# A change to a kernel

A Trainium2 kernel in Tile for eight cores. Each change is traced through the code before it is run; then its result is given, and at the end why.

## The inputs

From the reference program:

~~~python
kernel_name = 'mk_adj_resnorm_d2_adj_r2_6adcec'
_drawn_inputs = setup_float32
def setup_float32(seed: int=0):
    np.random.seed(seed)
    _w = jnp.asarray
    def _rec_inputs():
        import jax
        import jax.numpy as jnp
        _gk = jax.random.key(0)
        x = -0.0002928 + 1 * jax.random.normal(jax.random.fold_in(_gk, 1), (8192, 128), jnp.float32)
        _a = jax.random.bernoulli(jax.random.fold_in(_gk, 2), 0.000488281, (8192, 8192))
        _a = jnp.logical_or(_a, jnp.eye(8192, dtype=bool))
        _af = _a.astype(jnp.float32)
        _af = _af * jax.random.uniform(jax.random.fold_in(_gk, 3), (8192, 8192), jnp.float32, 0.05, 6.10351e-05)
        adj = _af
        return (x, adj)
    x, adj = _rec_inputs()
    def _L0_gnn_setup():
        import jax, jax.numpy as jnp
        import numpy as np
        N_NODES = 8192
        D_FEAT = 128
        key = jax.random.key(0)
        k1, k2, k3, k4 = jax.random.split(key, 4)
        X = jax.random.normal(k1, (N_NODES, D_FEAT), dtype=jnp.float32)
        A_hat = jax.random.uniform(k2, (N_NODES, N_NODES), dtype=jnp.float32) / N_NODES
        w = jax.random.uniform(k3, (N_NODES,), dtype=jnp.float32)
        W_agg = jax.random.normal(k4, (D_FEAT, D_FEAT), dtype=jnp.float32) / np.sqrt(D_FEAT)
        return {'X': X, 'A_hat': A_hat, 'w': w, 'W_agg': W_agg}
    _L0_gnn_all = _L0_gnn_setup()
    _L0_gnn_in = {k: v for k, v in _L0_gnn_all.items() if k in ('w', 'W_agg')}
    del _L0_gnn_all
    def _L1_gnn_setup():
        import jax, jax.numpy as jnp
        import numpy as np
        N = 8192
        F_IN = 128
        F_OUT = 128
        EPS = 0.0001
        key = jax.random.key(0)
        k1, k2, k3 = jax.random.split(key, 3)
        features = jax.random.normal(k1, (N, F_IN), dtype=jnp.float32)
        adj = jax.random.uniform(k2, (N, N), dtype=jnp.float32)
        limit = float(np.sqrt(6.0 / (F_IN + F_OUT)))
        weight = jax.random.uniform(k3, (F_IN, F_OUT), dtype=jnp.float32, minval=-limit, maxval=limit)
        return {'features': features, 'adj': adj, 'weight': weight}
    _L1_gnn_all = _L1_gnn_setup()
    _L1_gnn_in = {k: v for k, v in _L1_gnn_all.items() if k in ('weight',)}
    del _L1_gnn_all
    return {'x': x, 'adj': adj, 'L0_gnn_w': _L0_gnn_in['w'], 'L0_gnn_W_agg': _L0_gnn_in['W_agg'], 'L1_gnn_weight': _L1_gnn_in['weight']}
def setup_float32(seed=0):
    import zlib
    import numpy as np
    out = dict(_drawn_inputs(seed))
    spreads = {}
    factors = {}
    for name, (base, spread) in spreads.items():
        noise = np.random.default_rng([zlib.crc32(name.encode()), seed]).standard_normal(out[name].shape)
        drawn = base * np.exp(spread * noise) if base else spread * noise
        out[name] = jnp.asarray(drawn.astype(out[name].dtype))
    for name, factor in factors.items():
        out[name] = (out[name] * factor).astype(out[name].dtype)
    return out
def setup_inputs():
    return {k: jnp.asarray(v).astype(jnp.bfloat16) for k, v in setup_float32(0).items()}
~~~

## The kernel

This version passes the check below.

~~~python
from contextlib import ExitStack
import concourse.bass as bass
from concourse import mybir
from concourse.libnrt import PhysicalAddress, get_dma_mask_from_physical, logical_to_physical_core_id
F32 = mybir.dt.float32
BF16 = mybir.dt.bfloat16
ACTF = mybir.ActivationFunctionType
ALU = mybir.AluOpType
ENG = mybir.EngineType
NB = 4
NK = 8
NR = 8
P = 128
NSTAGE = 7
SPLIT = 48
XG = ((0, 2), (2, 5), (5, 8))
NG = len(XG)
NF = 2
ARRIVED = 3 * 16 + 4 * 8
def input_shard_spec():
    return {
        "adj": (("core_a", "core_b", "hbm"), None),
        "x": (("core_a", "core_b", "hbm"), None),
        "L0_gnn_w": (("core_a", "core_b", "hbm"),),
    }
class Plan:
    def __init__(self, ahead):
        self.tasks = {}
        self.ahead = ahead
    def add(self, name, eng, dur, deps=(), prio=0, lat=0.0, emit=None):
        self.tasks[name] = dict(eng=eng, dur=dur, deps=list(deps), prio=prio, lat=lat, emit=emit, n=len(self.tasks))
    def order(self):
        done, start, free = {}, {}, {}
        left = dict(self.tasks)
        while left:
            best = {}
            for name, t in left.items():
                if any(d not in done for d in t["deps"]):
                    continue
                ready = max([done[d] for d in t["deps"]], default=0.0)
                if t["eng"] == "dma" and t["prio"] and next(n for n in left if left[n]["eng"] == "dma" and left[n]["prio"]) != name:
                    continue
                best.setdefault(t["eng"], []).append((ready, name))
            pick = None
            for eng, c in best.items():
                f = free.get(eng, 0.0)
                s = max(f, min(r for r, _ in c))
                seen = s
                if eng in self.ahead:
                    urgent = [(left[n]["prio"], max(f, r)) for r, n in c if left[n]["prio"] <= 0 and r <= s + self.ahead[eng]]
                    if urgent:
                        seen = s = min(urgent)[1]
                    else:
                        seen = s + self.ahead[eng]
                name = min((n for r, n in c if r <= s), key=lambda n: (left[n]["prio"], left[n]["n"]))
                if pick is None or (seen, left[name]["n"]) < pick[:2]:
                    pick = (seen, left[name]["n"], name, s)
            name, s = pick[2:]
            t = left.pop(name)
            start[name] = s
            free[t["eng"]] = s + t["dur"]
            done[name] = s + t["dur"] + t["lat"]
        return sorted(start, key=lambda n: (start[n], self.tasks[n]["n"])), start
def kernel(tc, ins, outs):
    nc = tc.nc
    x, adj, wv, W0, W1 = (ins[k] for k in ("x", "adj", "L0_gnn_w", "L0_gnn_W_agg", "L1_gnn_weight"))
    out = outs[0]
    x_k = x[:, :].rearrange("(p e) d -> p (e d)", p=P, e=NK)
    w_k = wv[:].rearrange("(p e) -> p e", p=P, e=NK)
    a_k = adj[:, :].rearrange("(qq ii e) (r q c) -> e qq q ii r c", qq=4, ii=32, e=NK, r=NR, q=4, c=256)
    o_k = out[:, :].rearrange("(r p e) d -> p r e d", r=NR, p=P, e=NK)
    with ExitStack() as es:
        const = es.enter_context(tc.tile_pool(name="const", bufs=1))
        stage = es.enter_context(tc.tile_pool(name="stage", bufs=NSTAGE))
        work = es.enter_context(tc.tile_pool(name="work", bufs=2))
        ps0 = es.enter_context(tc.tile_pool(name="ps0", bufs=2, space=bass.MemoryType.PSUM))
        ps1 = es.enter_context(tc.tile_pool(name="ps1", bufs=1, space=bass.MemoryType.PSUM))
        psw = es.enter_context(tc.tile_pool(name="psw", bufs=2, space=bass.MemoryType.PSUM))
        Xs = const.tile([P, NR, NK, P], BF16, name="Xs")
        Xf = Xs[:].rearrange("p r e d -> p (r e d)")
        X1 = const.tile([P, NK, NR, P], BF16, name="X1")
        At = [const.tile([P, 32, 2, 4, 32], F32, name=f"At{b}") for b in range(NB)]
        w0 = const.tile([P, P], BF16, name="w0")
        w1 = const.tile([P, P], BF16, name="w1")
        w1l = const.tile([P, P], BF16, name="w1l")
        w1e = const.tile([P, P + 1], BF16, name="w1e")
        xo = const.tile([P, NK, P], BF16, name="xo")
        wl = const.tile([P, NK], BF16, name="wl")
        sg = const.tile([P, NK], F32, name="sg")
        sc = const.tile([P, NK], F32, name="sc")
        sel = const.tile([P, 1], F32, name="sel")
        eps = const.tile([P, 1], F32, name="eps")
        dmy = const.tile([P, 1], F32, name="dmy")
        wrm = const.tile([P, 4 * P], BF16, name="wrm")
        x1o = const.tile([P, NK, P], BF16, name="x1o")
        snd = [const.tile([P, P], BF16, name=f"snd{k}") for k in range(NK)]
        ones = const.tile([P, P], F32, name="ones")
        part = const.tile([P, 2, 4], F32, name="part")
        rows = const.tile([P, 4, 32], F32, name="rows")
        diag = const.tile([P, 32], F32, name="diag")
        inv = const.tile([P, P], F32, name="inv")
        xe = const.tile([P, P], F32, name="xe")
        hc = const.tile([P, P], BF16, name="hc")
        osd = [const.tile([P, 2, P], BF16, name=f"osd{b}") for b in range(NB)]
        yp = [const.tile([P, P], BF16, name=f"yp{n}") for n in range(2)]
        acc1 = [ps1.tile([P, 2, P], F32, name=f"acc1_{k}") for k in range(NB)]
        nc.vector.memset(eps[:], 1e-5)
        nc.vector.memset(wrm[:], 0.0)
        nc.gpsimd.memset(ones[:], 1.0)
        for y in yp:
            nc.gpsimd.memset(y[:], 1.0)
        for k in range(NK):
            nc.gpsimd.memset(snd[k][:, P - 1:P], 1.0)
        nc.gpsimd.iota(sel[:], pattern=[[0, 1]], base=-(P - 1), channel_multiplier=1, allow_small_or_imprecise_dtypes=True)
        cc = es.enter_context(tc.collective(
            replica_groups=[list(range(8))], shared_outs=[X1[:], Xs[:]], sems=2 * NK + 1 + NG))
        es.enter_context(tc.manual_schedule(engines={ENG.PE, ENG.DVE, ENG.Activation, ENG.Pool}))
        def consts():
            nc.scalar.activation(sg[:], wl[:], ACTF.Sigmoid)
            nc.scalar.activation(dmy[:], eps[:], ACTF.Abs_reciprocal_sqrt)
            nc.vector.tensor_scalar(sc[:], sg[:], -1.0, 2.0, op0=ALU.mult, op1=ALU.add)
        def late_consts():
            nc.gpsimd.dma_start(out=w1[:], in_=W1[:, :])
            nc.gpsimd.dma_start(out=w1l[:], in_=W1[P - 1:P, :].broadcast_to([P, P]))
            nc.gpsimd.tensor_sub(w1e[:, :P], w1[:], w1l[:])
            nc.gpsimd.tensor_scalar(w1e[:, P:], sel[:], 0.0, None, op0=ALU.is_equal)
            nc.gpsimd.iota(rows[:], pattern=[[-32, 4], [-1, 32]], base=0, channel_multiplier=1, allow_small_or_imprecise_dtypes=True)
            nc.gpsimd.tensor_scalar(rows[:], rows[:], 0.0, None, op0=ALU.is_equal)
            nc.gpsimd.tensor_add(rows[:, :2], rows[:, :2], rows[:, 2:])
            nc.gpsimd.tensor_add(diag[:], rows[:, 0], rows[:, 1])
        def moving(b):
            return At[b][:].rearrange("p t c a i -> p t (c a i)").bitcast(BF16).rearrange("p t (i two) -> p t i two", two=2)
        T = {}
        def everywhere(sends):
            for arm in tc.SwitchCoreId([ENG.Pool]):
                me = arm.logical % NR
                for slot, src, sem in sends:
                    sides = {}
                    for r in range(NR):
                        phys = logical_to_physical_core_id(arm.logical - me + r, arm.node_id_4)
                        pa = PhysicalAddress.from_phys(phys, node_id=arm.node_id_4)
                        mask = get_dma_mask_from_physical(arm.pa.phys, phys)
                        sides.setdefault(mask, []).append(bass.Dst(slot(me)) if r == me else bass.Dst(
                            slot(me), rid=pa.rid, pnc=pa.pnc, write_sem=sem.sem))
                    for mask in sorted(sides):
                        cc.remote_dma_fused([bass.RemoteDMATransfer(
                            srcs=[bass.Src(src)], dsts=sides[mask], dma_engine_mask=mask)])
        def gather_x():
            xf = xo[:].rearrange("p e d -> p (e d)")
            nc.sync.dma_start(out=xf, in_=x_k)
            everywhere([(lambda me, e0=e0, e1=e1: Xf[:, (me * NK + e0) * P:(me * NK + e1) * P],
                         xf[:, e0 * P:e1 * P], cc.sems[2 * NK + 1 + g]) for g, (e0, e1) in enumerate(XG)])
            for g, (e0, e1) in enumerate(XG):
                cc.wait_inc(cc.sems[2 * NK + 1 + g], ARRIVED, acquire=[Xs[:, :, e0:e1]])
            nc.gpsimd.dma_start(out=wl[:], in_=w_k)
            nc.gpsimd.dma_start(out=w0[:], in_=W0[:, :])
        def load_a(k, qq):
            st = T["st", k, qq] = stage.tile([P, NR, 256], BF16, name="st")
            for q in range(4):
                nc.sync.dma_start(out=st[32 * q:32 * q + 32], in_=a_k[k, qq, q])
        def transpose(k, qq, h):
            nc.vector.transpose(
                At[k // 2][:, 16 * h:16 * h + 16, k % 2, qq].rearrange("p (r b) i -> p r b i", b=NB),
                T["st", k, qq][:, 4 * h:4 * h + 4].rearrange("p r c -> p (r c)").bitcast(F32).rearrange(
                    "p (r jj b) -> p r b jj", r=4, b=NB))
        def l0(k, h, steps):
            if ("acc", k) not in T:
                T["acc", k] = ps0.tile([P, 8, 64], F32, name="acc0")
            acc = T["acc", k]
            Ab = moving(k // 2)
            c0 = (k % 2) * P + 64 * h
            for r, e in steps:
                nc.tensor.matmul(acc[:, h], Xs[:, r, e], Ab[:, r * 4 + e // 2, c0:c0 + 64, e % 2],
                                 start=(r == 0 and e == 0 and h == 0),
                                 stop=(r == NR - 1 and e == NK - 1), skip_group_check=True)
        def copy0(k):
            y = T["y", k] = work.tile([P, P], BF16, name="y0")
            nc.scalar.copy(y[:], T["acc", k][:, 0:2].rearrange("p h i -> p (h i)"))
        def mmz0(k):
            z = T["z", k] = psw.tile([P, 4 * P], F32, name="z")
            nc.tensor.matmul(z[:, :P], T["y", k][:], w0[:], start=True, stop=True)
        def relu0(k):
            t = T["t", k] = work.tile([P, P], F32, name="t0")
            nc.scalar.activation(t[:], T["z", k][:, :P], ACTF.Relu, scale=sg[:, k:k + 1])
        def stats(h, key, p0=0, p1=P):
            tag = str(key[0])
            st = work.tile([P, 6], F32, name=f"bs{tag}")
            mv = work.tile([P, 2], F32, name=f"mv{tag}")
            nc.vector.bn_stats(st[p0:p1], h[p0:p1])
            nc.vector.bn_aggr(mv[p0:p1], st[p0:p1])
            T[key] = [h, mv]
        def root(key, p0=0, p1=P):
            rs = work.tile([P, 1], F32, name=f"rs{key[0]}")
            nc.scalar.activation(rs[p0:p1], T[key][1][p0:p1, 1:2], ACTF.Abs_reciprocal_sqrt, bias=eps[p0:p1])
            T[key].append(rs)
        def normal(eng, dst, w, key, p0=0, p1=P):
            h, mv, rs = T[key]
            eng.tensor_scalar(dst, h[p0:p1, :w], mv[p0:p1, 0:1], rs[p0:p1], op0=ALU.subtract, op1=ALU.mult)
        def ln0(k):
            h_ = work.tile([P, P], F32, name="h0")
            nc.vector.scalar_tensor_tensor(h_[:], xo[:, k], sc[:, k:k + 1], T["t", k][:], op0=ALU.mult, op1=ALU.add)
            stats(h_, (0, k))
        def exch(k):
            h_, mv, rs = T[0, k]
            if k < NF:
                everywhere([(lambda me: X1[:, k, me], snd[k][:], cc.sems[k])])
                inc = ARRIVED
            else:
                inc = cc.remote_dma_broadcast_einops(X1[:, k], snd[k][:], remote_sem=cc.sems[k], repeat="R p d -> S p R d")
            nc.gpsimd.tensor_scalar(x1o[:, k], h_[:], mv[:, 0:1], rs[:], op0=ALU.subtract, op1=ALU.mult)
            if k == NK - 1:
                nc.gpsimd.tensor_scalar(xe[:], x1o[:, k], 1e-4, None, op0=ALU.add)
            cc.wait_inc(cc.sems[k], inc, acquire=[X1[:, k]])
        A = lambda n, h: (n, acc1[n][:, h])
        pieces = [(i, 0, P, A(i % 4, i // 4)) for i in range(NK - 1)]
        pieces += [(NK - 1, SPLIT, P, A(3, 1)), (NK - 1, 0, SPLIT, A(1, 0))]
        NI = len(pieces)
        started = set()
        def columns(n):
            _, p0, p1, _ = pieces[n]
            return [(a, a + 64) for a in (0, 64)] if p1 - p0 == P else [(p0, p1)]
        def l1(k, n, a, z):
            i, p0, p1, (bank, acc) = pieces[n]
            Ab = moving(i // 2)
            c0 = (i % 2) * P
            bank = (bank, n == NI - 1)
            for r in range(NR):
                nc.tensor.matmul(acc[:, a:z], X1[:, k, r], Ab[:, r * 4 + k // 2, c0 + a:c0 + z, k % 2],
                                 start=bank not in started, stop=k == NK - 1 and r == NR - 1, skip_group_check=True)
                started.add(bank)
        def rowsum(qq, h):
            st = T["st", NK - 1, qq][:, 4 * h:4 * h + 4]
            nc.scalar.activation(st, st, ACTF.Copy, accum_out=part[:, h, qq:qq + 1])
        def spread():
            nc.gpsimd.tensor_add(part[:, 0], part[:, 0], part[:, 1])
            nc.gpsimd.tensor_tensor(rows[:], diag[:].unsqueeze(1).to_broadcast([P, 4, 32]),
                                    part[:, 0].unsqueeze(2).to_broadcast([P, 4, 32]), op=ALU.mult)
        def total():
            T["sum"] = ps0.tile([P, 8, 64], F32, name="acc0")
            nc.tensor.matmul(T["sum"][:, 0:2].rearrange("p h i -> p (h i)"), ones[:],
                             rows[:].rearrange("p q i -> p (q i)"), start=True, stop=True)
        def invert():
            nc.vector.reciprocal(inv[:], T["sum"][:, 0:2].rearrange("p h i -> p (h i)"))
        def scale1(n):
            _, p0, p1, (_, acc) = pieces[n]
            y = T["y1", n] = yp[n - NI]
            nc.vector.tensor_tensor(y[:, p0:p1], acc[:, p0:p1], inv[:, p0:p1], op=ALU.mult)
        def last1(n):
            p1 = pieces[n][2]
            h_ = work.tile([P, P], F32, name="h1")
            nc.vector.scalar_tensor_tensor(h_[:p1], T["z1", n][:p1, :P], 0.0, xe[:p1], op0=ALU.max, op1=ALU.add)
            stats(h_, (1, n), 0, p1)
        def centre(n):
            p1 = pieces[n][2]
            h, mv = T[1, n][:2]
            nc.vector.tensor_scalar(hc[:p1], h[:p1], mv[:p1, 0:1], None, op0=ALU.subtract)
        def finish(n, dst):
            p1 = pieces[n][2]
            nc.vector.tensor_scalar(dst, hc[:p1], T[1, n][2][:p1], None, op0=ALU.mult)
        def copy1(n):
            _, p0, p1, (_, acc) = pieces[n]
            y = T["y1", n] = work.tile([P, P], BF16, name="y1")
            nc.scalar.copy(y[:, p0:p1], acc[:, p0:p1])
        def mmz1(n):
            z = T["z1", n] = psw.tile([P, 4 * P], F32, name="z")
            nc.tensor.matmul(z[:, :P + 1], T["y1", n][:], w1e[:], start=True, stop=True)
        def recip1(n):
            p0, p1 = 0, pieces[n][2]
            rr = T["rr", n] = work.tile([P, 1], F32, name="rr")
            nc.vector.reciprocal(rr[p0:p1], T["z1", n][p0:p1, P:P + 1])
        def relu1(n):
            p0, p1 = 0, pieces[n][2]
            t = T["t1", n] = work.tile([P, P], F32, name="t1")
            z, rr = T["z1", n], T["rr", n]
            nc.scalar.activation(t[p0:p1], z[p0:p1, :P], ACTF.Relu, scale=rr[p0:p1])
        def ln1(n):
            i, p0, p1 = pieces[n][0], 0, pieces[n][2]
            h_ = work.tile([P, P], F32, name="h1")
            nc.vector.scalar_tensor_tensor(h_[p0:p1], T["t1", n][p0:p1], 1e-4, x1o[p0:p1, i], op0=ALU.add, op1=ALU.add)
            stats(h_, (1, n), p0, p1)
        def store(n):
            i, p0, p1, _ = pieces[n]
            b, c = i // 2, i % 2
            if b < NB - 1:
                if c == 0:
                    return
                Ost = Xf[:, 2048 * b:2048 * b + 2048].rearrange("p (r c d) -> p r c d", r=NR, c=2)
                inc = cc.remote_dma_broadcast_einops(Ost, osd[b][:], remote_sem=cc.sems[NK + n], repeat="R p c d -> S p R c d")
                cc.wait_inc(cc.sems[NK + n], inc, acquire=[Ost])
                nc.sync.dma_start(out=o_k[:, :, 2 * b:2 * b + 2].rearrange("p r e d -> p r (e d)"),
                                  in_=Ost.rearrange("p r c d -> p r (c d)"))
                return
            Ost = Xf[:, 2048 * b:2048 * b + 2048].rearrange("p (r c d) -> p r c d", r=NR, c=2)
            mine = Ost[p0:p1, :, c]
            inc = cc.remote_dma_broadcast_einops(mine, osd[b][p0:p1, c], remote_sem=cc.sems[NK + n], repeat="R p d -> S p R d")
            cc.wait_inc(cc.sems[NK + n], inc, acquire=[mine])
            if c == 1:
                for a, z in ((p0, p0 + 32), (p0 + 32, p1)):
                    nc.sync.dma_start(out=o_k[a:z, :, 2 * b:2 * b + 2].rearrange("p r e d -> p r (e d)"),
                                      in_=Ost[a:z].rearrange("p r c d -> p r (c d)"))
        def warm(n):
            for _ in range(n):
                nc.tensor.matmul(acc1[3][:].rearrange("p a i -> p (a i)"), wrm[:, :P], wrm[:, :2 * P], start=True, stop=True)
        gather_x()
        warm(52)
        pl = Plan({"dve": 0.45, "pe": 0.05, "act": 1.0})
        halves = [(k, qq) for k in range(NK) for qq in range(4)]
        loads = [("A", n) for n in range(32)]
        small = {}
        pl.add("start", "dma", 1.15 + 0.76)
        for g, (e0, e1) in enumerate(XG):
            pl.add(("X", g), "p2p", (4.5 if g == 0 else 0.0) + 1.2 * (e1 - e0))
        pl.add("own", "own", 3.5)
        for g in range(NG):
            pl.add(("S", g), "dma", 0.2 * (XG[g][1] - XG[g][0]), ["own"])
        for ld in loads:
            deps = [("T", ld[1] - NSTAGE, 1)] if ld[0] == "A" and ld[1] >= NSTAGE else []
            for q in range(3):
                pl.add(ld + (q,), "dma", 0.397 + small.get(ld, 0), deps, prio=1)
            emit = lambda kq=halves[ld[1]]: load_a(*kq)
            pl.add(ld, "dma", 0.397 + small.get(ld, 0), deps, prio=1, lat=1.0)
            pl.add(("I",) + ld, "sp", 0.1, deps, emit=emit)
        pl.add("C", "dve", 0.1, [("X", NG - 1)], emit=consts)
        pl.add("W", "pool", 2.0, [("x", 3)], emit=late_consts)
        for n, (k, qq) in enumerate(halves):
            for h in range(2):
                pl.add(("T", n, h), "dve", 0.61, [("A", n)], prio=1, lat=0.12, emit=lambda k=k, qq=qq, h=h: transpose(k, qq, h))
        for k in range(NK):
            for h in range(2):
                td = [("T", 4 * k + 2 * h + a, c) for c in range(2) for a in range(2)]
                if k < 2:
                    for g, (e0, e1) in enumerate(XG):
                        steps = [(r, e) for r in range(NR) for e in range(e0, e1)]
                        pl.add(("M", k, h, g), "pe", 0.265 * (e1 - e0), td + [("X", g)], prio=1,
                               emit=lambda k=k, h=h, steps=steps: l0(k, h, steps))
                else:
                    for c in range(2):
                        steps = [(r, e) for r in range(4 * c, 4 * c + 4) for e in range(NK)]
                        pl.add(("M", k, h, c), "pe", 1.06, td[:2 * c + 2], prio=1,
                               emit=lambda k=k, h=h, steps=steps: l0(k, h, steps))
            md = [m for m in pl.tasks if m[0] == "M" and m[1] == k]
            pl.add(("c0", k), "act", 0.36, md, lat=0.18, emit=lambda k=k: copy0(k))
            pl.add(("z0", k), "pe", 0.07, [("c0", k)], lat=0.2, emit=lambda k=k: mmz0(k))
            pl.add(("r0", k), "act", 0.25, [("z0", k), "C"], lat=0.2, emit=lambda k=k: relu0(k))
            pl.add(("n0", k), "dve", 0.8, [("r0", k)], lat=0.2, prio=1, emit=lambda k=k: ln0(k))
            pl.add(("q0", k), "act", 0.19, [("n0", k)], lat=0.14, emit=lambda k=k: root((0, k)))
            pl.add(("e0", k), "dve", 0.26, [("q0", k)], lat=0.0, prio=0 if k < NF else 1, emit=lambda k=k: normal(nc.vector, snd[k][:, :P - 1], P - 1, (0, k)))
            pl.add(("x", k), "pool", 0.1, [("e0", k)], lat=1.4, emit=lambda k=k: exch(k))
            pl.add(("d", k), "dma", 0.23 if k < NF else 0.73, [("x", k)], lat=2.2 if k < NF else 0.55, prio=0)
            for n, (i, p0, p1, _) in enumerate(pieces):
                for a, z in columns(n):
                    pl.add(("L", k, n, a), "pe", max(0.204, 0.00414 * (z - a)), [("d", k)] + [("T", 4 * i + c, 1) for c in range(a // 32, (z + 31) // 32)],
                           prio=2 + n + k / 100, emit=lambda k=k, n=n, a=a, z=z: l1(k, n, a, z))
        for qq in range(4):
            for h in range(2):
                pl.add(("R", qq, h), "act", 1.45, [("T", 4 * NK - 4 + qq, h)], lat=0.1, prio=2, emit=lambda qq=qq, h=h: rowsum(qq, h))
        pl.add("rows", "pool", 0.7, [("R", qq, h) for qq in range(4) for h in range(2)], lat=0.1, emit=spread)
        pl.add("sum", "pe", 0.3, ["rows", ("c0", NK - 2)], lat=0.2, emit=total)
        pl.add("inv", "dve", 0.9, ["sum"], lat=0.1, emit=invert)
        for n, (i, p0, p1, _) in enumerate(pieces):
            cols, p0 = columns(n), 0
            dst = osd[i // 2][:p1, i % 2]
            zd = [("c1", n)] + ([("b1" if n < NI else "n1", n - 2)] if n >= 2 else [])
            ld = [("L", k, n, a) for k in range(NK) for a, _ in cols]
            if n < NI - 2:
                pl.add(("c1", n), "act", 0.36, ld, lat=0.18, emit=lambda n=n: copy1(n))
                pl.add(("z1", n), "pe", 0.07, zd, lat=0.1, emit=lambda n=n: mmz1(n))
                pl.add(("a1", n), "dve", 0.1, [("z1", n), "W"], lat=0.1, emit=lambda n=n: recip1(n))
                pl.add(("b1", n), "act", 0.25, [("a1", n)], lat=0.2, emit=lambda n=n: relu1(n))
                pl.add(("n1", n), "dve", 0.75, [("b1", n)], lat=0.2, emit=lambda n=n: ln1(n))
                pl.add(("q1", n), "act", 0.19, [("n1", n)], lat=0.14, emit=lambda n=n, p0=p0, p1=p1: root((1, n), p0, p1))
                pl.add(("e1", n), "dve", 0.26, [("q1", n)],
                       emit=lambda n=n, p0=p0, p1=p1, dst=dst: normal(nc.vector, dst, P, (1, n), p0, p1))
            else:
                pl.add(("c1", n), "dve", 0.2, ld + ["inv"], lat=0.18, emit=lambda n=n: scale1(n))
                pl.add(("z1", n), "pe", 0.07, zd, lat=0.2, emit=lambda n=n: mmz1(n))
                pl.add(("n1", n), "dve", 0.75, [("z1", n)], lat=0.12, emit=lambda n=n: last1(n))
                pl.add(("q1", n), "act", 0.19, [("n1", n)], lat=0.14, emit=lambda n=n, p0=p0, p1=p1: root((1, n), p0, p1))
                if n == NI - 1:
                    pl.add(("h1", n), "dve", 0.26, [("n1", n)], emit=lambda n=n: centre(n))
                    pl.add(("e1", n), "dve", 0.16, [("q1", n), ("h1", n)], emit=lambda n=n, dst=dst: finish(n, dst))
                else:
                    pl.add(("e1", n), "dve", 0.26, [("q1", n)],
                           emit=lambda n=n, p0=p0, p1=p1, dst=dst: normal(nc.vector, dst, P, (1, n), p0, p1))
            pl.add(("s", n), "pool", 0.1, [("e1", n)], lat=2.0, emit=lambda n=n: store(n))
        for t in ("c1", "z1", "n1", "q1", "h1", "e1"):
            pl.tasks[t, NI - 1]["prio"] = -1
        seq, start = pl.order()
        pe_free = None
        for name in seq:
            t = pl.tasks[name]
            if t["eng"] == "pe":
                if pe_free is not None and start[name] - pe_free > 1.0:
                    warm(int((start[name] - pe_free - 0.3) / 0.131))
                pe_free = start[name] + t["dur"]
            if pl.tasks[name]["emit"]:
                pl.tasks[name]["emit"]()
~~~

## The check

Each version is built for the chip and then run in the instruction-level simulator with its race detector on. The run must end, and the outputs must be finite and agree with the reference within bounds. A version can fail by a data race, a semaphore race, a deadlock, NaN or inf, wrong values, a read of memory that it has not written, or a refusal by the build. The simulator fills memory that was never written with NaN and refuses most reads of bytes that still belong to an earlier tile. Tile gives a tile its slot at its first write; tiles of one tag take their slots in the order in which the code first writes them, while other ready work may be reordered; a deadlock over slots is found when the kernel is built.

## Change 1, to the kernel above

~~~diff
--- before.py
+++ after.py
@@ -353,7 +353,7 @@
                            prio=2 + n + k / 100, emit=lambda k=k, n=n, a=a, z=z: l1(k, n, a, z))
         for qq in range(4):
             for h in range(2):
-                pl.add(("R", qq, h), "act", 1.45, [("T", 4 * NK - 4 + qq, h)], lat=0.1, prio=2, emit=lambda qq=qq, h=h: rowsum(qq, h))
+                pl.add(("R", qq, h), "act", 1.05, [("T", 4 * NK - 4 + qq, h)], lat=0.1, prio=2, emit=lambda qq=qq, h=h: rowsum(qq, h))
         pl.add("rows", "pool", 0.7, [("R", qq, h) for qq in range(4) for h in range(2)], lat=0.1, emit=spread)
         pl.add("sum", "pe", 0.3, ["rows", ("c0", NK - 2)], lat=0.2, emit=total)
         pl.add("inv", "dve", 0.9, ["sum"], lat=0.1, emit=invert)
@@ -363,12 +363,12 @@
             zd = [("c1", n)] + ([("b1" if n < NI else "n1", n - 2)] if n >= 2 else [])
             ld = [("L", k, n, a) for k in range(NK) for a, _ in cols]
             if n < NI - 2:
-                pl.add(("c1", n), "act", 0.36, ld, lat=0.18, emit=lambda n=n: copy1(n))
+                pl.add(("c1", n), "act", 0.36, ld, lat=0.18, prio=1, emit=lambda n=n: copy1(n))
                 pl.add(("z1", n), "pe", 0.07, zd, lat=0.1, emit=lambda n=n: mmz1(n))
                 pl.add(("a1", n), "dve", 0.1, [("z1", n), "W"], lat=0.1, emit=lambda n=n: recip1(n))
-                pl.add(("b1", n), "act", 0.25, [("a1", n)], lat=0.2, emit=lambda n=n: relu1(n))
+                pl.add(("b1", n), "act", 0.25, [("a1", n)], lat=0.2, prio=1, emit=lambda n=n: relu1(n))
                 pl.add(("n1", n), "dve", 0.75, [("b1", n)], lat=0.2, emit=lambda n=n: ln1(n))
-                pl.add(("q1", n), "act", 0.19, [("n1", n)], lat=0.14, emit=lambda n=n, p0=p0, p1=p1: root((1, n), p0, p1))
+                pl.add(("q1", n), "act", 0.19, [("n1", n)], lat=0.14, prio=1, emit=lambda n=n, p0=p0, p1=p1: root((1, n), p0, p1))
                 pl.add(("e1", n), "dve", 0.26, [("q1", n)],
                        emit=lambda n=n, p0=p0, p1=p1, dst=dst: normal(nc.vector, dst, P, (1, n), p0, p1))
             else:
@@ -385,6 +385,10 @@
             pl.add(("s", n), "pool", 0.1, [("e1", n)], lat=2.0, emit=lambda n=n: store(n))
         for t in ("c1", "z1", "n1", "q1", "h1", "e1"):
             pl.tasks[t, NI - 1]["prio"] = -1
+        for n in range(2, NI):
+            for t, last in (("c1", "z1"), ("b1", "n1"), ("n1", "e1")):
+                if (t, n) in pl.tasks:
+                    pl.tasks[t, n]["deps"].append((last, n - 2))
         seq, start = pl.order()
         pe_free = None
         for name in seq:
~~~

### Trace

1. The hunks in order.
- `("R", qq, h)`: planned ACT duration goes from 1.45 to 1.05. `rowsum`, the `st` tiles and `part` are unchanged.
- `c1`, `b1`, `q1` for n < 7 get `prio=1`; all three are ACT tasks. They touch tags `y1`, `t1`, `rs1`.
- The new loop over n = 2..8 appends edges c1(n)←z1(n-2), b1(n)←n1(n-2), n1(n)←e1(n-2). They concern two-slot tags `y1`, `t1`, `h1`, `mv1`. No instruction, operand or semaphore is added.

2. Do the edges name existing tasks, without a cycle? `pieces` has 7+2 entries, so NI = 9. z1, n1, e1 exist for 0..8; b1 only for 0..6. n=2: c1(2)←z1(0), b1(2)←n1(0), n1(2)←e1(0). n=5 is alike. n=7: c1←z1(5), n1←e1(5), and b1(7) is skipped by `if (t, n) in pl.tasks`. n=8: c1←z1(6), n1←e1(6). Every edge points to a smaller n, and no task of a smaller n depends on a larger one. No cycle, so `order()` always finds a candidate.

3. Is the emitted sequence still topological? A task starts at `s` with `r <= s`, where r is the latest `done` of its deps, and every dep has a positive duration. `sorted(start, ...)` therefore puts deps first. Nonzero priority changes which ready task goes first, not this property.

4. Can ACT now order a third tile's first write ahead of the first tile's last reader?
- `y1`: written in c1(n), read by z1(n); the new edge covers n-2.
- `t1`: b1 writes, n1 reads; covered.
- `h1`, `mv1`: n1 writes, e1 is the last reader; covered. `bs1` lives inside n1.
- `rs1`: q1(n) follows n1(n), which follows e1(n-2).
- `rr`: a1(n) follows z1(n), which follows b1(n-2), the reader, through `zd`.
- `z`: a1(n-2) and b1(n-2) precede z1(n) by the same edge. For 7 and 8, `zd` names b1(5) and b1(6), which exist.

The `z` tag is shared with layer 0, but c1 needs L with k=7, hence d(7) and so all of layer 0's k=7 chain. These edges assume near-n order: c1 ties are broken by `n`, and L priority is `2 + n + k / 100`, so order holds to estimate.

5. Is `acc0` safe if R moves earlier? `total` takes a third `acc0` tile, and "sum" lists `("c0", NK - 2)`. If acc 7 is already open, the slot taken is acc 6's, read by c0(6) before. If not, it is acc 5's, older still. Closed by that dep.

6. Does `rowsum` destroy data sooner? It writes `st` in place for k=7 halves, after T(28+qq, h), which reads the same r range. No load follows load 31, so nothing reuses those slots.

7. Could a new PE gap insert `warm` on live data? `warm` writes all of `acc1[3]` with start=True, and pieces 3 and 7 live there. A planned gap above 1.0 between their first L and c1(3) or c1(7) would give wrong values. Loads take 1.59 each, so counting the loads and `start` alone T(31) lies near 54. M work is about 34, and L without k=7 about 30. By d(7), near 61 on that count, PE has had roughly 19 for L, leaving about 11 pending: no gap. After d(7), L runs on to about 70. R's 8×1.05 starts near 50 and yields to c0, r0, q0, ending near 60; "inv" follows near 62, before L(7,7) ends. So scale1(7) need not wait for `inv`. A gap after it meets a consumed bank; piece 8 is in bank 1. The shorter R and lower c1 priority bring `inv` forward, which makes this exposure smaller. It closes by estimate, not by an edge.

8. Can stores overtake? s(7) reads the c=0 half that s(6) waits for, with no edge between them. Chain 7 from c1 to e1 is about 1.85, chain 6 about 2.64. Piece 7's L is lowest but one in priority, so most of its eight 0.331 steps come after piece 6: about 2.6 of lag. Order s(6), s(7) holds by estimate. Odd n sending `osd[b]` likewise needs e1(n-1), one 4-step piece earlier.

9. Does Pool gain a cycle? "rows" waits on R only, and R waits on transposes, never on x(7) or a store. Remote sends and `ARRIVED` waits keep their semaphores and counts.

10. The change reorders ACT work; added edges state the two-slot reuse which the priorities could disturb. The riskiest access is c1's write of a `y1` slot while an older z1 is pending, closed by `("c1", "z1")` with `n - 2`. Residual risk is the planner's exact order in steps 7 and 8. A pass is forecast.

Verdict before the run: it passes the check (chance of passing: 87 in 100).

### Result

The version passed the check.

## Why change 1 passed

A near version deadlocked:

~~~text
concourse.bass_interp.DeadlockException: Deadlock detected!
Tile h1_7561 (needed by I-7562, InstTensorScalarPtr from kernel.py::279) is waiting for a slot of tag 'h1' (without tag= or offset=, a tile's tag is its name) of pool 'work' (bufs=2); all of that tag's slots are held by h1_7495, h1_7525.
If the tiles on a line above must be live at the same time, raise bufs= for their tag or give some of them another tag.
Core 0, ins I-7565, InstBNStats from kernel.py::189 deadlocked waiting for instruction I-7562, InstTensorScalarPtr from kernel.py::279 to complete in instruction I-7565
[cut]
~~~

From that version to this one:

~~~diff
--- before.py
+++ after.py
@@ -386,4 +386,8 @@
         for t in ("c1", "z1", "n1", "q1", "h1", "e1"):
             pl.tasks[t, NI - 1]["prio"] = -1
+        for n in range(2, NI):
+            for t, last in (("c1", "z1"), ("b1", "n1"), ("n1", "e1")):
+                if (t, n) in pl.tasks:
+                    pl.tasks[t, n]["deps"].append((last, n - 2))
         seq, start = pl.order()
         pe_free = None
~~~

The place most likely to break is the two-slot `work` tag `h1`. `last1` and `ln1` allocate it in `n1`, and its last reader in most pieces is `normal` in `e1`, which follows `q1` on ACT. Within the plan, `n1` and `e1` run on DVE, whose order is fixed by `manual_schedule`.

Once `c1`, `b1` and `q1` carry `prio=1`, they no longer count as `urgent` in `order()`, which asks for a priority of 0 or less. ACT then no longer waits up to `self.ahead` for them, so an `R` task can start just before `q1` is ready, and a late `q1` holds `e1` back. The plan may then put a third `n1` before the first `e1`.

The near version, without the added loop, shows this. The first write of `h1_7561` waited for a slot while `h1_7495` and `h1_7525` held both. `I-7565`, the `InstBNStats` that reads the new tile, waited behind `I-7562`. Likely the `e1` that would free a slot stood later in the same DVE order; the message does not name it.

The pair `("n1", "e1")`, appended as `(last, n - 2)`, makes n1(n) wait for e1(n-2), so every sequence that `order()` returns frees a slot first. The pairs `("c1", "z1")` and `("b1", "n1")` do the same for `y1` and `t1`. The deciding rule, two slots per tag with first writes in code order, comes from the code's `bufs=2`, the stated check and the message.

On a chip. No chip run of this version is shown, and a pass in the simulator leaves that open.

The trace in hindsight. The forecast was right. Step 4 decided it: it matched each two-slot tag of layer 1 to its last reader and closed `h1` by e1(n-2).

One phrase of step 8 is false: "one 4-step piece earlier" has no basis, since a full piece has 16 L tasks, two column halves for each of 8 k. Its remark that piece 7's L is lowest but one in priority is true by `prio=2 + n + k / 100`.

Step 4 is wrong that the edges "assume near-n order": in any order they leave at most one live tile of a tag for the even n and one for the odd n, which two slots hold. Step 10 named a `y1` slot as the riskiest access, but the tag that deadlocked in the near version was `h1`.

Steps 7 and 8 rested on estimated times, a guess. The "about 70" of step 7 does not follow from its own figures: 61, plus 11 pending, plus about 4.2 for the L tasks of k=7, is about 76. The pass settles for this schedule that no `warm` spoiled `acc1[3]` and that the stores ended rightly.

To carry over. When task priorities in a hand-planned schedule change, check for every two-slot tag that the plan, by an edge, by a path of edges or by the order it returns, puts the last reader of tile n-2 before the first write of tile n.
